# Tidying of the Vector engine's step semaphores and of the wait selection in the output projection

A Trainium2 kernel in raw Bass, reviewed for correctness before it was run.

## The reference

~~~python
import numpy as np
import jax
import jax.numpy as jnp
def _softmax(x, axis=-1):
    return jax.nn.softmax(x, axis=axis)
def _gelu(x):
    return jax.nn.gelu(x, approximate=True)
def _silu(x):
    return jax.nn.silu(x)
def _sigmoid(x):
    return jax.nn.sigmoid(x)
def _layernorm(x, axis=-1, eps=1e-05):
    m = jnp.mean(x, axis=axis, keepdims=True)
    v = jnp.var(x, axis=axis, keepdims=True)
    return (x - m) / jnp.sqrt(v + eps)
def _scatter_add(tgt, idx, src, axis=0):
    return tgt.at[idx].add(src)
def _segment_sum(src, seg, n):
    return jax.ops.segment_sum(src, seg, n)
kernel_name = 'mk_xattn_seq_d1_seqx_r2_51e4e8'
def setup_inputs(seed: int=0):
    np.random.seed(seed)
    _w = jnp.asarray
    def _rec_inputs():
        import jax
        import jax.numpy as jnp
        _rk = jax.random.key(seed)
        x = -0.0001548 + 1 * jax.random.normal(jax.random.fold_in(_rk, 1), (4, 2048, 640), jnp.float32)
        _lenS = 2048 - jax.random.randint(jax.random.fold_in(_rk, 7), (4,), 0, max(1, 2048 // 4) + 1, jnp.int32)
        _lenS2 = 154 - jax.random.randint(jax.random.fold_in(_rk, 8), (4,), 0, max(1, 154 // 4) + 1, jnp.int32)
        _ctx_768P = jax.random.normal(jax.random.fold_in(_rk, 11), (4, 16, 384), jnp.float32)
        _ctx_768c = jax.random.dirichlet(jax.random.fold_in(_rk, 511), 0.3 * jnp.ones((16,), jnp.float32), (4, 154))
        _ctx_768t = jnp.einsum('bsk,bkd->bsd', _ctx_768c, _ctx_768P)
        _ctx_768t = _ctx_768t * jax.lax.rsqrt(jnp.mean(jnp.square(_ctx_768t)) + 1e-12) * 0.953939
        ctx_768 = 0.00141353 + 0.998943 * (_ctx_768t + 0.3 * jax.random.normal(jax.random.fold_in(_rk, 611), (4, 154, 384), jnp.float32))
        return (x, ctx_768)
    x, ctx_768 = _rec_inputs()
    def _L0_xattn_setup():
        import jax, jax.numpy as jnp
        import numpy as np
        HEADS = 8
        NUM_TOKENS = 4
        CROSS_ATTENTION_DIM = 384
        def _mha(q, k, v, heads=HEADS):
            B, Sq, H = q.shape
            Sk = k.shape[1]
            d = H // heads
            qh = q.reshape(B, Sq, heads, d).transpose(0, 2, 1, 3)
            kh = k.reshape(B, Sk, heads, d).transpose(0, 2, 1, 3)
            vh = v.reshape(B, Sk, heads, d).transpose(0, 2, 1, 3)
            scores = jnp.einsum('bhqd,bhkd->bhqk', qh, kh) * jnp.asarray(d, q.dtype) ** (-0.5)
            probs = jax.nn.softmax(scores, axis=-1)
            out = jnp.einsum('bhqk,bhkd->bhqd', probs, vh)
            return out.transpose(0, 2, 1, 3).reshape(B, Sq, H)
        key = jax.random.key(seed)
        ks = jax.random.split(key, 10)
        B, S, H, CAD, T = (4, 512, 640, CROSS_ATTENTION_DIM, NUM_TOKENS)
        sc = 0.02
        return {'hidden_states': jax.random.normal(ks[0], (B, S, H), jnp.float32), 'encoder_hidden_states': jax.random.normal(ks[1], (B, 77 + T, CAD), jnp.float32), 'Wq': jax.random.normal(ks[2], (H, H), jnp.float32) * sc, 'Wk': jax.random.normal(ks[3], (CAD, H), jnp.float32) * sc, 'Wv': jax.random.normal(ks[4], (CAD, H), jnp.float32) * sc, 'Wq_ca': jax.random.normal(ks[5], (T, H), jnp.float32) * sc, 'Wk_ca': jax.random.normal(ks[6], (CAD, H), jnp.float32) * sc, 'Wv_ca': jax.random.normal(ks[7], (CAD, H), jnp.float32) * sc, 'Wout': jax.random.normal(ks[8], (H, H), jnp.float32) * sc, 'b_out': jnp.zeros((H,), jnp.float32)}
    _L0_xattn_all = _L0_xattn_setup()
    _L0_xattn_in = {k: v for k, v in _L0_xattn_all.items() if k in ('Wq', 'Wk', 'Wv', 'Wq_ca', 'Wk_ca', 'Wv_ca', 'Wout', 'b_out')}
    del _L0_xattn_all
    return {'x': x, 'ctx_768': ctx_768, 'L0_xattn_Wq': _L0_xattn_in['Wq'], 'L0_xattn_Wk': _L0_xattn_in['Wk'], 'L0_xattn_Wv': _L0_xattn_in['Wv'], 'L0_xattn_Wq_ca': _L0_xattn_in['Wq_ca'], 'L0_xattn_Wk_ca': _L0_xattn_in['Wk_ca'], 'L0_xattn_Wv_ca': _L0_xattn_in['Wv_ca'], 'L0_xattn_Wout': _L0_xattn_in['Wout'], 'L0_xattn_b_out': _L0_xattn_in['b_out']}
def reference(x, ctx_768, L0_xattn_Wq, L0_xattn_Wk, L0_xattn_Wv, L0_xattn_Wq_ca, L0_xattn_Wk_ca, L0_xattn_Wv_ca, L0_xattn_Wout, L0_xattn_b_out):
    import jax
    import jax.numpy as jnp
    def _L0_xattn_ref(hidden_states, encoder_hidden_states, Wq, Wk, Wv, Wq_ca, Wk_ca, Wv_ca, Wout, b_out):
        import jax, jax.numpy as jnp
        import numpy as np
        HEADS = 8
        NUM_TOKENS = 4
        CROSS_ATTENTION_DIM = 384
        def _mha(q, k, v, heads=HEADS):
            B, Sq, H = q.shape
            Sk = k.shape[1]
            d = H // heads
            qh = q.reshape(B, Sq, heads, d).transpose(0, 2, 1, 3)
            kh = k.reshape(B, Sk, heads, d).transpose(0, 2, 1, 3)
            vh = v.reshape(B, Sk, heads, d).transpose(0, 2, 1, 3)
            scores = jnp.einsum('bhqd,bhkd->bhqk', qh, kh) * jnp.asarray(d, q.dtype) ** (-0.5)
            probs = jax.nn.softmax(scores, axis=-1)
            out = jnp.einsum('bhqk,bhkd->bhqd', probs, vh)
            return out.transpose(0, 2, 1, 3).reshape(B, Sq, H)
        residual = hidden_states
        unet_size = residual.shape[1]
        end_pos = encoder_hidden_states.shape[1] - NUM_TOKENS
        enc = encoder_hidden_states[:, :end_pos, :]
        ca = encoder_hidden_states[:, end_pos:, :]
        query = hidden_states @ Wq
        keyt = enc @ Wk
        valt = enc @ Wv
        hs = _mha(query, keyt, valt)
        ca_q1 = jnp.einsum('btc,th->bch', ca, Wq_ca)
        indices = np.linspace(0, CROSS_ATTENTION_DIM - 1, unet_size).astype(np.int64)
        ca_q1 = ca_q1[:, indices, :]
        ca_hs1 = _mha(ca_q1, residual, residual)
        ca_q2 = ca_hs1 @ Wq
        ca_k2 = ca @ Wk_ca
        ca_v2 = ca @ Wv_ca
        ca_hs2 = _mha(ca_q2, ca_k2, ca_v2)
        out = hs + ca_hs2
        out = out @ Wout + b_out
        out = out + residual
        return out
    x = _L0_xattn_ref(x, ctx_768, L0_xattn_Wq, L0_xattn_Wk, L0_xattn_Wv, L0_xattn_Wq_ca, L0_xattn_Wk_ca, L0_xattn_Wv_ca, L0_xattn_Wout, L0_xattn_b_out)
    return x
_drawn_inputs = setup_inputs
def setup_inputs(seed=0):
    import zlib
    import numpy as np
    out = dict(_drawn_inputs(seed))
    spreads = {'L0_xattn_b_out': (0.0, 0.1)}
    factors = {'L0_xattn_Wq': 8.0, 'L0_xattn_Wk': 8.0, 'L0_xattn_Wq_ca': 8.0, 'L0_xattn_Wk_ca': 8.0}
    for name, (base, spread) in spreads.items():
        noise = np.random.default_rng([zlib.crc32(name.encode()), seed]).standard_normal(out[name].shape)
        drawn = base * np.exp(spread * noise) if base else spread * noise
        out[name] = jnp.asarray(drawn.astype(out[name].dtype))
    for name, factor in factors.items():
        out[name] = (out[name] * factor).astype(out[name].dtype)
    return out
~~~

## The kernel before

This version passed the check below.

Parts that the change does not touch are left out, as marked.

~~~python
from contextlib import ExitStack
import numpy as np
import concourse.bass as bass
from concourse import mybir
F32 = mybir.dt.float32
F32R = mybir.dt.float32r
ACT = mybir.ActivationFunctionType
ALU = mybir.AluOpType
AX_X = mybir.AxisListType.X
B, S, HID = 4, 2048, 640
HEADS, DH = 8, 80
CAD, TOK, CTX = 384, 4, 154
KEYS = CTX - TOK
SCALE = float(DH) ** -0.5
P = 128
KT = HID // P
CT = CAD // P
CHUNK = 512
CHUNKS = S // CHUNK
ST = CHUNK // P
NST = S // P
VW = DH + 1
REM = KEYS - P
GRP = 4
HT = HEADS * TOK
HALF = HID // 2
BH = B * HT
ROW_OF = np.linspace(0, CAD - 1, S).astype(np.int64)
WIN0 = [int(ROW_OF[CHUNK * i]) for i in range(CHUNKS)]
WIN = max(int(ROW_OF[CHUNK * i + CHUNK - 1]) - WIN0[i] + 1 for i in range(CHUNKS))
TILE_HEADS = [[h for h in range(HEADS) if h * DH < (j + 1) * P and (h + 1) * DH > j * P] for j in range(KT)]
PAIRS = [(j, h) for j in range(KT) for h in TILE_HEADS[j]]
PAIR_AT = {jh: n for n, jh in enumerate(PAIRS)}
BANK_HEADS = [[0, 1, 2], [3, 4, 5], [6, 7]]
# ... lines 35 to 42 left out
RUNS = score_runs()
SLOTS = S // P
def turns():
    order = [("x", 0, kt) for kt in range(KT)] + [("q", 0, j) for j in range(KT)] + [("gather", 0)]
    for s in range(SLOTS):
        c, t = divmod(s, ST)
        ahead = c + 1 < CHUNKS
        if t == ST - 1 and ahead:
            order += [("q", c + 1, j) for j in range(KT)]
        order += [("p", s, part) for part in range(3)]
# ... lines 53 to 58 left out
    for name in order:
        bank = name[2] if name[0] == "o" else 1 - bank
        use[name] = (bank, used[bank], copied[bank])
        used[bank] += 1
        copied[bank] += name[0] != "o"
    return use, used, copied
X_EARLY = [[], [0], [2], []]
X_LATE = [[], [1], [3, 4], []]
GATHER_AT = 1
T_USE, T_USED, T_COPIED = turns()
T_HIGH = {}
# ... lines 70 to 72 left out
T_HIGHS = len(T_HIGH)
START = 1
GX = CHUNKS * KT
GX_BANKS = 4
GX_LAG = 3
def constants():
# ... lines 79 to 95 left out
    spread = np.tile(np.eye(TOK, dtype=np.float32), (1, 3 * HEADS))
    return {"spread": spread, "ident": ident, "head_of": head_of, "block_of": block_of, "pick": pick, "rem_of": rem_of,
            "last_row": last_row, "hi_lo": hi_lo}
class Steps:
    def __init__(self, eng, sem, rounds, per_round):
        self.eng, self.sem, self.base, self.per_round, self.n = eng, sem, rounds * per_round, per_round, 0
    def done(self, instruction):
        instruction.then_inc(self.sem, 1)
        self.n += 1
        self.eng.wait_ge(self.sem, self.base + self.n)
    def close(self):
        assert self.n == self.per_round, (self.n, self.per_round)
def cross_attention(nc, x, ctx, Wq, Wk, Wv, Wq_ca, Wk_ca, Wv_ca, Wout, b_out,
                    c_ident, c_head_of, c_block_of, c_pick, c_rem_of, c_last_row, c_hi_lo, c_spread, out):
    with ExitStack() as stack:
        def sb(name, shape, dt=F32):
            return stack.enter_context(nc.sbuf_tensor(name, shape, dt))
        def sem(name):
            return stack.enter_context(nc.semaphore(name))
# ... lines 115 to 123 left out
        wg_h, wg_l = sb("wg_h", [P, KT, 3 * HT], F32R), sb("wg_l", [P, KT, 3 * HT], F32R)
        m2 = sb("m2", [VW, HEADS, B, HT + 1])
        vw2_b = sb("vw2_b", [3 * HT + 2, HID], F32R)
        vw2_all = nc.dram_tensor("vw2_all", (3, B * HT, HID), F32, kind="Internal").ap()
        xc = sb("xc", [P, 2 * ST, HID])
        xt_h, xt_l = sb("xt_h", [P, KT, CHUNK], F32R), sb("xt_l", [P, KT, CHUNK], F32R)
        cawork = sb("cawork", [P, 2 * NST * VW + 4 * CAD])
        xh = cawork[:, 0:2 * NST * VW].rearrange("p (k s v) -> p k s v", k=2, s=NST)
        caw = cawork[:, 2 * NST * VW:].rearrange("p (k c) -> p k c", k=4)
        wk = cawork[:, 0:CT * HID].rearrange("p (k n) -> p k n", k=CT)
        wv = cawork[:, CT * HID:2 * CT * HID].rearrange("p (k n) -> p k n", k=CT)
        ca_rows4 = sb("ca_rows4", [TOK, CAD])
        ca_all = sb("ca_all", [3 * HT, CAD], F32R)
        ca_head = sb("ca_head", [3 * HT + 1, 2, CAD], F32R)
        hsu = sb("hsu", [P, 2, CAD])
        ctx_in = hsu
        enc_t = sb("enc_t", [P, CT, KEYS])
        unit_max = sb("unit_max", [P, 2, 2 * CT])
        row_max = sb("row_max", [P, 2, CT])
        z_rec = sb("z_rec", [WIN, CHUNKS])
        z_norm = sb("z_norm", [WIN, CHUNKS, HT])
        s2 = sb("s2", [WIN, CHUNKS, HT])
        s2_max = sb("s2_max", [WIN, CHUNKS * HEADS])
        p2 = sb("p2", [WIN, CHUNKS, HT])
        p2_rep = sb("p2_rep", [WIN, CHUNKS, 3, HT])
        p2_chunk = sb("p2_chunk", [WIN, 3 * HT])
        pick = sb("pick", [WIN, CHUNK])
        p2_rows = sb("p2_rows", [3 * HT + 2, 2, CHUNK], F32R)
        keys_h, keys_l = sb("keys_h", [P, len(PAIRS), KEYS], F32R), sb("keys_l", [P, len(PAIRS), KEYS], F32R)
        v_main = sb("v_main", [P, HEADS, VW])
        v_rem = sb("v_rem", [GRP * REM, 2, GRP, VW])
        v_tail = sb("v_tail", [REM, HID])
        qt_h, qt_l = sb("qt_h", [P, KT, CHUNK], F32R), sb("qt_l", [P, KT, CHUNK], F32R)
        g = qt_l[0:3 * HT + 1, 0:CHUNKS, :].rearrange("p j s -> p (j s)")
        o_norm = sb("o_norm", [P, HID])
        probs = sb("probs", [P, HEADS, KEYS])
        probs_rem = sb("probs_rem", [P, HEADS, REM])
        probs_t = sb("probs_t", [P, HEADS + 2, P])
        neg_max = sb("neg_max", [P, 2, HEADS])
        o_rec = sb("o_rec", [P, HEADS])
        ot_h, ot_l = sb("ot_h", [P, 2, HID], F32R), sb("ot_l", [P, 2, HID], F32R)
        o_tile = sb("o_tile", [P, 2, HID])
        stage_w = xc[:, 0:KT, :]
        wq_t = [xc[:, KT + j, :] for j in range(3)] + [o_norm[:, :], probs_t[:, 5:10, :].rearrange("p a b -> p (a b)")]
        vw2_h, vw2_l = ot_h[:, 0, :], ot_l[:, 0, :]
        m2_rows = o_tile[:, 1, :]
        k2_bd = probs_t[:, 0:KT, :]
        wqca_in, bias_in, ca_rows = o_tile[0:TOK, 0, :], o_tile[3 * HT:3 * HT + 2, 0, :], o_tile[0:B * TOK, 1, 0:CAD]
        bias_tmp = o_tile[3 * HT:3 * HT + 2, 1, :]
        probs_flat = probs[:, :, :].rearrange("p a b -> p (a b)")
        small_n, kv2_n = CT * B * TOK + KT * TOK, 2 * KT * B * TOK
        small_t = probs_flat[:, 0:small_n]
        ca_t = small_t[:, 0:CT * B * TOK].rearrange("p (k n) -> p k n", k=CT)
        wqca_t = small_t[:, CT * B * TOK:].rearrange("p (k n) -> p k n", k=KT)
        kv2_t = probs_flat[:, small_n:small_n + kv2_n].rearrange("p (a j n) -> p a j n", a=2, j=KT)
        wg_full = probs_flat[:, small_n + kv2_n:small_n + kv2_n + KT * HT].rearrange("p (k n) -> p k n", k=KT)
        v2_at = small_n + kv2_n + KT * HT
        v2_bd = probs_flat[:, v2_at:v2_at + KT * BH].rearrange("p (k n) -> p k n", k=KT)
        ps_t = stack.enter_context(nc.psum_tensor("ps_t", [P, 2, 512], F32))
        ps_s = stack.enter_context(nc.psum_tensor("ps_s", [P, 3, 512], F32))
        ps_w = stack.enter_context(nc.psum_tensor("ps_w", [P, 3, 512], F32))
        ps_t_flat = ps_t[:, :, :].rearrange("p a b -> p (a b)")
        ps_s_flat = ps_s[:, :, :].rearrange("p a b -> p (a b)")
        ps_w_flat = ps_w[:, :, :].rearrange("p a b -> p (a b)")
        su_in, su_wq_in, su_wout_in = sem("su_in"), sem("su_wq_in"), sem("su_wout_in")
        su_turned, kv2_full, m2_rows_full, vw2_full, m2_full = (
            sem("su_turned"), sem("kv2_full"), sem("m2_rows_full"), sem("vw2_full"), sem("m2_full"))
        su_turned_ready, kv2_ready, m2_rows_ready, vw2_ready, m2_ready, wo_ready = (
            sem("su_turned_ready"), sem("kv2_ready"), sem("m2_rows_ready"), sem("vw2_ready"), sem("m2_ready"),
            sem("wo_ready"))
        dve_setup, dve_batch, dve_head, dve_p2, dve_tile = (
            sem("dve_setup"), sem("dve_batch"), sem("dve_head"), sem("dve_p2"), sem("dve_tile"))
        kv_in, enc_full, enc_ready, kv_full, keys_ready, vals_ready, v_rem_in = (
            sem("kv_in"), sem("enc_full"), sem("enc_ready"), sem("kv_full"), sem("keys_ready"),
            sem("vals_ready"), sem("v_rem_in"))
        ones_set = sem("ones_set")
        xc_in = [sem("xc_in0"), sem("xc_in1")]
        gx_turned, gx_high, gx_low, gx_used, g_high, g_ready = (
            sem("gx_turned"), sem("gx_high"), sem("gx_low"), sem("gx_used"), sem("g_high"), sem("g_ready"))
        ca_ready, keys_high = sem("ca_ready"), sem("keys_high")
        xh_in = [sem("xh_in0"), sem("xh_in1")]
        head_set, max_full, max_free, rmax_ready, rmax_t, head_ready = (
            sem("head_set"), sem("max_full"), sem("max_free"), sem("rmax_ready"), sem("rmax_t"), sem("head_ready"))
        sc_full, w_ready, w_used, hsu_ready, z_full, z_free = (
            sem("sc_full"), sem("w_ready"), sem("w_used"), sem("hsu_ready"), sem("z_full"),
            sem("z_free"))
        z_rec_ready, s2_added = sem("z_rec_ready"), sem("s2_added")
        s2_ready, e2_ready, p2_ready = sem("s2_ready"), sem("e2_ready"), sem("p2_ready")
        pick_in, p2c_ready = sem("pick_in"), sem("p2c_ready")
        vw2_out, vw2_in, t_high = sem("vw2_out"), sem("vw2_in"), sem("t_high")
        t_full, t_free = [sem("t_full0"), sem("t_full1")], [sem("t_free0"), sem("t_free1")]
        s_full, nmax_ready, p_ready, rem_ready = sem("s_full"), sem("nmax_ready"), sem("p_ready"), sem("rem_ready")
        ov_full, on_ready, ot_high, ot_low, y_full, ya_ready, y_ready = (
            sem("ov_full"), sem("on_ready"), sem("ot_high"), sem("ot_low"), sem("y_full"),
            sem("ya_ready"), sem("y_ready"))
        stored = [sem("stored0"), sem("stored1")]
        x_rows = x.rearrange("b (c t p) n -> (b c) p t n", t=ST, p=P)
        x_heads = x.rearrange("b (s p) n -> b p s n", p=P)
        out_rows = out.rearrange("b (n p) h -> (b n) p h", p=P)
        SETUP_LOADS = 15
        KV_LOADS = 5
        block = stack.enter_context(nc.Block())
        def bank_of(use):
            return T_USE[use][0]
        def filled(b, use):
            return b * T_USED[T_USE[use][0]] + T_USE[use][1] + 1
        def before(b, use):
            return START + b * T_COPIED[T_USE[use][0]] + T_USE[use][2]
        def copied(b, use):
            return before(b, use) + 1
        gx_banks = [ps_t[:, 0, :], ps_t[:, 1, :], ps_s[:, 2, :], ps_w[:, 1, :]]
        g_banks = [ps_w[0:3 * HT, 0, :], ps_w[0:3 * HT, 2, :]]
        @block.sync
        def _(sp):
            sp.dma_start(ident[:, :], c_ident).then_inc(su_wq_in, 16)
            sp.dma_start(stage_w, Wq.rearrange("(k p) n -> p k n", p=P)).then_inc(su_wq_in, 16)
            sp.dma_start(wk, Wk_ca.rearrange("(k p) n -> p k n", p=P)).then_inc(su_in, 16)
            sp.dma_start(wv, Wv_ca.rearrange("(k p) n -> p k n", p=P)).then_inc(su_in, 16)
            sp.wait_ge(kv2_ready, 1)
            sp.dma_start(stage_w, Wout.rearrange("(k p) n -> p k n", p=P)).then_inc(su_wout_in, 16)
            with sp.Fori(0, B) as b:
                sp.wait_ge(s2_ready, START + b)
                sp.dma_start(wk, Wk.rearrange("(k p) n -> p k n", p=P)).then_inc(kv_in, 16)
                sp.dma_start(wv, Wv.rearrange("(k p) n -> p k n", p=P)).then_inc(kv_in, 16)
                sp.dma_start(ctx_in[:, 0, :], ctx[bass.ds(b, 1), 0:P, :].rearrange("a p n -> p (a n)")).then_inc(kv_in, 16)
                sp.dma_start(ctx_in[0:REM, 1, :],
                             ctx[bass.ds(b, 1), P:KEYS, :].rearrange("a p n -> p (a n)")).then_inc(kv_in, 16)
                sp.dma_start(ca_rows4[:, :],
                             ctx[bass.ds(b, 1), KEYS:CTX, :].rearrange("a p n -> p (a n)")).then_inc(kv_in, 16)
                def load_x(i, k):
                    sp.dma_start(xc[:, k * ST:(k + 1) * ST, :],
                                 x_rows[bass.ds(b * CHUNKS + i, 1)].rearrange("a p t n -> p (a t) n")).then_inc(xc_in[k], 16)
                def load_head(h, k):
                    sp.dma_start(xh[:, k, :, 0:DH],
                                 x_heads[bass.ds(b, 1), :, :, bass.ds(h * DH, DH)].rearrange("a p s d -> p (a s) d")).then_inc(xh_in[k], 16)
                sp.wait_ge(y_ready, START + b * NST)
                sp.wait_ge(wo_ready, 1)
                load_x(0, 0)
                load_x(1, 1)
                for i in range(2, CHUNKS):
                    sp.wait_ge(gx_turned, b * GX + (i - 1) * KT)
                    load_x(i, i % 2)
# ... lines 266 to 290 left out
        def _(pe):
# ... lines 292 to 324 left out
            pe.wait_ge(kv2_ready, 1)
            for half in range(2):
                for j in range(KT):
                    last = mm(ps_s[:, half, 0:HALF], k2_bd[:, j, :], wq_t[j][:, half * HALF:(half + 1) * HALF], j == 0, j == KT - 1)
            last.then_inc(m2_rows_full, 1)
            pe.wait_ge(su_wout_in, 16)
            for half in range(2):
                for j in range(KT):
                    last = mm(ps_t[:, half, 0:HALF], v2_bd[:, j, :], stage_w[:, j, half * HALF:(half + 1) * HALF], j == 0, j == KT - 1)
            last.then_inc(vw2_full, 1)
            pe.wait_ge(m2_rows_ready, 1)
# ... lines 336 to 344 left out
            with pe.Fori(0, B) as b:
# ... lines 346 to 352 left out
                for j in range(KT):
                    for c in range(CT):
                        mm(ps_s[:, j // 3, j % 3 * KEYS:(j % 3 + 1) * KEYS], wk[:, c, j * P:(j + 1) * P],
                           enc_t[:, c, :], c == 0, c == CT - 1)
                for half in range(2):
                    cols = slice(half * HALF, (half + 1) * HALF)
                    tail = (ps_s[0:REM, 2, 0:HALF], ps_t[0:REM, 1, 0:HALF])[half]
                    for c in range(CT):
                        mm(ps_w[:, half, 0:HALF], enc_t[:, c, 0:P], wv[:, c, cols], c == 0, c == CT - 1)
                    for c in range(CT):
                        mm(tail, enc_t[:, c, P:KEYS], wv[:, c, cols], c == 0, c == CT - 1)
                mm(ps_w[0:3 * HT, 2, 0:CAD], spread[:, :], ca_rows4[:, :], True, True).then_inc(kv_full, 1)
                pe.wait_ge(vals_ready, b + 1)
                for m in range(GX + GX_LAG):
# ... lines 367 to 373 left out
                    if m >= GX_LAG:
                        i, kt = divmod(m - GX_LAG, KT)
                        pe.wait_ge(gx_low, b * GX + m - GX_LAG + 1)
                        if kt == 0 and i == 1:
                            pe.wait_ge(ca_ready, b + 1)
                        if kt == 0 and i > 1:
                            pe.wait_ge(g_ready, b * CHUNKS + i - 1)
                        mm3(g_banks[i % 2], wg_h[:, kt, :], wg_l[:, kt, :], xt_h[:, kt, :], xt_l[:, kt, :], kt == 0,
                            kt == KT - 1).then_inc(gx_used, 1)
                def max_unit(h, k, u):
                    c, half = u // 2, u % 2
                    if not (isinstance(h, int) and h == 0 and u < 2):
                        pe.wait_ge(max_free, (b * HEADS + h) * 2 * CT + u - 1)
                    dst = ps_t if half else ps_s
                    for m in range(2):
                        s0 = (half * 2 + m) * 512
                        last = mm(dst[:, m, :], ca_head[0:3 * HT, k, c * P:(c + 1) * P], g[0:3 * HT, s0:s0 + 512], True, True)
                    last.then_inc(max_full, 1)
                def turn_max(h, k):
                    pe.wait_ge(rmax_ready, b * HEADS + h + 1)
                    pe.wait_ge(z_free, START + b * HEADS + (h - 1 if not isinstance(h, int) or h else 0))
                    for c in range(CT):
                        last = nc.tensor.transpose(ps_w[0:1, 2, c * P:(c + 1) * P], row_max[:, k, c:c + 1], ident[:, :])
                    last.then_inc(rmax_t, 1)
                def weights_sum(h, k):
                    pe.wait_ge(hsu_ready, START + b * HEADS + h + 1)
                    pe.wait_ge(z_free, START + b * HEADS + h)
                    for w in range(CHUNKS):
                        last = mm(ps_w[0:WIN, 2, w * (HT + 1):(w + 1) * (HT + 1)], hsu[0:VW, k, WIN0[w]:WIN0[w] + WIN],
                                  m2[:, h, b, :] if isinstance(h, int) and isinstance(b, int) else
                                  m2[:, bass.ds(h, 1), bass.ds(b, 1), :].rearrange("p a c n -> p (a c n)"), True, True)
                    last.then_inc(z_full, 1)
                def scores(h, k, st):
                    mm(ps_w[:, st % 2, 0:CAD], g[:, st * P:(st + 1) * P], ca_head[:, k, :], True, True).then_inc(sc_full, 1)
                def head(h, k, first, last_one):
                    hh = b * HEADS + h
                    if not last_one:
                        pe.wait_ge(head_set, hh + 2)
                        max_unit(h + 1, 1 - k, 0)
                        max_unit(h + 1, 1 - k, 1)
                    pe.wait_ge(xh_in[k], 16 * (b * (HEADS // 2) + (h // 2 if isinstance(h, int) else hp) + 1))
                    for st in range(NST):
                        pe.wait_ge(w_ready, hh * NST + st + 1)
# ... lines 417 to 419 left out
                        if st + 2 < NST:
                            scores(h, k, st + 2)
                        if st == 3 and not first:
                            weights_sum(h - 1, 1 - k)
                        if not last_one:
                            if st % 2 == 0 and 0 < st < 10:
                                max_unit(h + 1, 1 - k, st // 2 + 1)
                            if st == 12:
# ... lines 428 to 452 left out
                tile0, chunk0 = b * SLOTS, b * CHUNKS
                def turn_for_q(c, kts):
                    if 0 in kts:
                        pe.wait_ge(xc_in[c % 2], 16 * (b * CHUNKS + 2 + c // 2 + 1))
                    for kt in kts:
                        use = ("x", c, kt)
                        pe.wait_ge(t_free[bank_of(use)], before(b, use))
                        turn_x(c % 2, kt, ps_t[:, bank_of(use), :], t_full[bank_of(use)])
                def queries(c):
                    if c:
                        pe.wait_ge(ot_low, tile0 + c * ST - 1)
                    for j in range(KT):
                        use = ("q", c, j)
                        if j == 0:
                            pe.wait_ge(t_free[bank_of(use)], before(b, use))
                            pe.wait_ge(t_free[1 - bank_of(use)], before(b, ("q", c, 1)))
                        elif j > 1:
                            pe.wait_ge(t_free[bank_of(use)], before(b, use))
                        cols = slice(j * P, (j + 1) * P)
                        for kt in range(KT):
                            last = mm3(ps_t[:, bank_of(use), :], wq_h[:, kt, cols], wq_l[:, kt, cols], xt_h[:, kt, :],
                                       xt_l[:, kt, :], kt == 0, kt == KT - 1)
                        last.then_inc(t_full[bank_of(use)], 1)
                def gather(c):
                    use = ("gather", c)
                    pe.wait_ge(pick_in, 16 * (chunk0 + c + 1))
                    pe.wait_ge(p2c_ready, chunk0 + c + 1)
                    pe.wait_ge(t_free[bank_of(use)], before(b, use))
                    mm(ps_t[0:3 * HT, bank_of(use), :], p2_chunk[:, :], pick[:, :], True, True).then_inc(t_full[bank_of(use)], 1)
                def tile_scores(s):
                    c, t = divmod(s, ST)
                    if s:
                        pe.wait_ge(p_ready, tile0 + s)
                    seen = None
                    for bank, j, h0, hs in RUNS:
                        if t == 0:
                            pe.wait_ge(t_free[bank_of(("q", c, j))], copied(b, ("q", c, j)))
                        c0 = (h0 - BANK_HEADS[bank][0]) * KEYS
                        at = PAIR_AT[(j, h0)]
                        rows = slice(t * P, (t + 1) * P)
                        last = mm3(ps_s[:, bank, c0:c0 + hs * KEYS], qt_h[:, j, rows], qt_l[:, j, rows],
                                   keys_h[:, at:at + hs, :].rearrange("p h k -> p (h k)"),
                                   keys_l[:, at:at + hs, :].rearrange("p h k -> p (h k)"), bank != seen, True)
                        seen = bank
                    last.then_inc(s_full, 1)
                def turn_weights(s, parts):
                    if parts[0] == 0:
                        if s:
                            pe.wait_ge(ot_low, tile0 + s)
                        pe.wait_ge(p_ready, tile0 + s + 1)
                    else:
                        pe.wait_ge(rem_ready, tile0 + s + 1)
                    for part in parts:
                        use = ("p", s, part)
                        bank = bank_of(use)
                        pe.wait_ge(t_free[bank], before(b, use))
                        if part < 2:
                            for q in range(GRP):
                                last = turned(ps_t[:, bank, q * P:(q + 1) * P], probs[:, GRP * part + q, 0:P])
                        else:
                            for r in range(2):
                                last = turned(ps_t[0:GRP * REM, bank, r * P:(r + 1) * P],
                                              probs_rem[:, GRP * r:GRP * (r + 1), :].rearrange("p q k -> p (q k)"))
                        last.then_inc(t_full[bank], 1)
                def values(s):
                    banks = (2, 0)
                    for r in range(2):
                        use = ("p", s, r)
                        pe.wait_ge(t_free[bank_of(use)], copied(b, use))
                        if r == 1:
                            pe.wait_ge(ya_ready, START + tile0 + s)
                        for q in range(GRP):
                            h = GRP * r + q
                            mm(ps_w[:, banks[r], q * VW:(q + 1) * VW], probs_t[:, h, :], v_main[:, h, :], q == 0, False)
                    use = ("p", s, 2)
                    pe.wait_ge(t_free[bank_of(use)], copied(b, use))
                    for r in range(2):
                        mm(ps_w[:, banks[r], 0:GRP * VW], probs_t[0:GRP * REM, HEADS + r, :],
                           v_rem[:, r, :, :].rearrange("p q v -> p (q v)"), False, True).then_inc(ov_full, 1)
                def turn_o(s):
                    pe.wait_ge(on_ready, tile0 + s + 1)
                    for bank in range(2):
                        pe.wait_ge(t_free[bank], before(b, ("o", s, bank)))
                    for j in range(KT):
                        last = turned(ps_t_flat[:, j * P:(j + 1) * P], o_norm[:, j * P:(j + 1) * P])
                        if j in (3, 4):
                            last.then_inc(t_full[j - 3], 1)
                def project(s, half, kts=range(KT)):
                    c, t = divmod(s, ST)
                    if kts[0]:
                        pass
                    elif half == 0:
                        pe.wait_ge(ot_low, tile0 + s + 1)
                        if t == 0:
                            pe.wait_ge(t_free[bank_of(("gather", c))], copied(b, ("gather", c)))
                    else:
                        pe.wait_ge(y_ready, START + tile0 + s)
                    cols = slice(half * HALF, (half + 1) * HALF)
                    for kt in kts:
                        rows = slice(kt * P, (kt + 1) * P)
                        mm3(ps_w[:, half, 0:HALF], ot_h[:, s % 2, rows], ot_l[:, s % 2, rows], wo_h[:, kt, cols],
                            wo_l[:, kt, cols], kt == 0, False)
                    if kts[-1] == KT - 1:
                        mm(ps_w[:, half, 0:HALF], p2_rows[:, c % 2, t * P:(t + 1) * P], vw2_b[:, cols], False,
                           True).then_inc(y_full, 1)
                turn_for_q(0, range(KT))
                queries(0)
                gather(0)
                tile_scores(0)
                pe.wait_ge(vw2_in, 16 * 3 * (b + 1))
                for s in range(SLOTS):
                    c, t = divmod(s, ST)
                    if s + 1 < SLOTS:
                        if t == ST - 1:
                            queries(c + 1)
                        tile_scores(s + 1)
                    turn_weights(s, (0, 1))
                    if s:
                        project(s - 1, 0)
                    turn_weights(s, (2,))
                    if c + 1 < CHUNKS:
                        turn_for_q(c + 1, X_EARLY[t])
                    values(s)
                    if c + 1 < CHUNKS:
                        turn_for_q(c + 1, X_LATE[t])
                        if t == GATHER_AT:
                            gather(c + 1)
                    if s:
                        project(s - 1, 1, range(0, 2))
                    turn_o(s)
                    if s:
                        project(s - 1, 1, range(2, KT))
                project(SLOTS - 1, 0)
                project(SLOTS - 1, 1)
        @block.scalar
        def _(act):
            copy, exp = ACT.Copy, ACT.Exp
            for dst, src in (
                (o_tile[0:TOK, 0, :], Wq_ca), (head_of[:, :, :], c_head_of), (block_of[:, :], c_block_of),
                (rem_of[:, :], c_rem_of), (last_row[:, :], c_last_row),
                (hi_lo[3 * HT:3 * HT + 2, :], c_hi_lo), (spread[:, :], c_spread),
                (bias_in[0:1, :], b_out.rearrange("(a n) -> a n", a=1)),
                (bias_in[1:2, :], b_out.rearrange("(a n) -> a n", a=1)),
            ):
                act.dma_start(dst, src).then_inc(su_in, 16)
            for b in range(B):
                act.dma_start(o_tile[b * TOK:(b + 1) * TOK, 1, 0:CAD], ctx[b, KEYS:CTX, :]).then_inc(su_in, 16)
            act.wait_ge(vw2_ready, 1)
            for r, part in enumerate((vw2_h, vw2_l, vw2_h)):
                act.dma_start(vw2_all[r], part.bitcast(F32)).then_inc(vw2_out, 16)
            with act.Fori(0, B) as b:
                act.wait_ge(enc_full, b + 1)
                nc.scalar.activation(enc_t[:, :, :].rearrange("p c k -> p (c k)"), ps_t[:, 0, 0:CT * KEYS], copy).then_inc(enc_ready, 1)
                act.wait_ge(kv_full, b + 1)
                for half in range(2):
                    nc.scalar.activation(v_main[:, half * GRP:(half + 1) * GRP, 0:DH],
                                         ps_w[:, half, 0:HALF].rearrange("p (h d) -> p h d", h=GRP), copy)
                    tail = (ps_s[0:REM, 2, 0:HALF], ps_t[0:REM, 1, 0:HALF])[half]
                    last = nc.scalar.activation(v_tail[:, half * HALF:(half + 1) * HALF], tail, copy)
                last.then_inc(vals_ready, 1)
                def g_high_part(i):
                    act.wait_ge(gx_used, b * GX + (i + 1) * KT)
                    nc.scalar.activation(g[0:3 * HT, i * CHUNK:(i + 1) * CHUNK], g_banks[i % 2], copy).then_inc(g_high, 1)
                for m in range(GX):
                    i, kt = divmod(m, KT)
                    act.wait_ge(gx_turned, b * GX + m + 1)
                    if i:
                        act.wait_ge(gx_used, b * GX + m - KT + 1)
                    nc.scalar.activation(xt_h[:, kt, :], gx_banks[m % GX_BANKS], copy).then_inc(gx_high, 1)
                    if i and kt == GX_LAG:
                        g_high_part(i - 1)
                g_high_part(CHUNKS - 1)
# ... lines 625 to 627 left out
                def head(h, k, first):
                    hh = b * HEADS + h
                    for st in range(NST):
                        if st == 1 and not first:
                            copy_sums(h - 1, 1 - k)
                        act.wait_ge(sc_full, START + hh * NST + st + 1)
# ... lines 634 to 669 left out
                for s in range(SLOTS):
                    c, t = divmod(s, ST)
                    if t == ST - 1 and c + 1 < CHUNKS:
                        for j in range(KT):
                            high(qt_h[:, j, :], ("q", c + 1, j))
# ... lines 675 to 694 left out
        def _(dve):
            v = nc.vector
            steps = Steps(dve, dve_setup, 0, 0)
            for started in (s2_ready, y_ready, ya_ready, z_free, hsu_ready, sc_full, *t_free, *stored):
                dve.sem_inc(started, START)
# ... lines 700 to 739 left out
            dve.wait_ge(m2_rows_full, 1)
            for half in range(2):
                last = v.tensor_copy(m2_rows[:, half * HALF:(half + 1) * HALF], ps_s[:, half, 0:HALF])
            last.then_inc(m2_rows_ready, 1)
            dve.wait_ge(vw2_full, 1)
# ... lines 745 to 755 left out
            with dve.Fori(0, B) as b:
                dve.wait_ge(kv_full, b + 1)
                steps = Steps(dve, dve_batch, b, 1)
                v.memset(g[3 * HT:3 * HT + 1, :].bitcast(F32), 1.0)
                v.memset(xh[:, :, :, DH:VW], 1.0).then_inc(ones_set, 1)
# ... lines 761 to 770 left out
                for m in range(GX):
# ... lines 772 to 777 left out
                    if 1 <= m <= len(PAIRS):
# ... lines 779 to 782 left out
                        if m == len(PAIRS):
                            last.then_inc(keys_ready, 1)
                    if i and kt == GX_LAG:
                        g_low_part(i - 1)
                g_low_part(CHUNKS - 1)
                def set_head(h, k):
                    v.tensor_scalar(ca_head[0:3 * HT, k, :], ca_all[:, :],
                                    block_of[:, bass.ds(h, 1)] if not isinstance(h, int) else block_of[:, h:h + 1],
                                    None, ALU.mult).then_inc(head_set, 1)
                def maxima(h, k, adding=None):
                    first = (b * HEADS + h) * 2 * CT
                    for u in range(2 * CT):
                        if u == 3 and adding is not None:
                            add_head(adding)
                        dve.wait_ge(max_full, first + u + 1)
                        src = ps_t if u % 2 else ps_s
                        v.tensor_reduce(unit_max[:, k, u:u + 1], src[:, 0:2, :], mybir.AxisListType.XY, ALU.max).then_inc(max_free, 1)
                    dve.wait_ge(max_free, first + 2 * CT)
# ... lines 801 to 803 left out
                def add_head(h):
# ... lines 805 to 808 left out
                    dve.wait_ge(z_rec_ready, hh + 1)
                    first = isinstance(h, int) and h == 0
                    v.tensor_tensor((s2 if first else z_norm)[:, :, :], z[:, :, 0:HT],
                                    z_rec[:, :].unsqueeze(2).broadcast_to([WIN, CHUNKS, HT]), ALU.mult).then_inc(z_free, 1)
                    dve.wait_ge(z_free, START + hh + 1)
# ... lines 814 to 817 left out
                def head(h, k, first):
                    dve.wait_ge(sc_full, START + (b * HEADS + h) * NST)
                    set_head(h + 1, 1 - k)
                    maxima(h + 1, 1 - k, None if first else h - 1)
                set_head(0, 0)
                maxima(0, 0)
# ... lines 824 to 831 left out
                dve.wait_ge(s2_added, (b + 1) * (HEADS - 1))
                steps = Steps(dve, dve_p2, b, 4)
                by_head = lambda a: a[:, :, :].rearrange("p w (h t) -> p (w h) t", t=TOK)
                spread_t = s2_max[:, :].unsqueeze(2).broadcast_to([WIN, CHUNKS * HEADS, TOK])
# ... lines 836 to 845 left out
                tile0 = b * SLOTS
                steps = Steps(dve, dve_tile, b, CHUNKS + 3 * SLOTS)
                dve.wait_ge(p2_ready, b + 1)
                def low(dst, high_part, use):
# ... lines 850 to 875 left out
                def normalise(s):
                    for r in range(2):
                        dve.wait_ge(ov_full, (tile0 + s) * 2 + r + 1)
                        o = ps_w[:, 2 if r == 0 else 0, 0:GRP * VW].rearrange("p (q v) -> p q v", q=GRP)
                        steps.done(v.reciprocal(o_rec[:, r * GRP:(r + 1) * GRP], o[:, :, DH]))
                        last = v.tensor_tensor(o_norm[:, r * HALF:(r + 1) * HALF].rearrange("p (q d) -> p q d", q=GRP),
                                               o[:, :, 0:DH],
                                               o_rec[:, r * GRP:(r + 1) * GRP].unsqueeze(2).broadcast_to([P, GRP, DH]), ALU.mult)
                    last.then_inc(on_ready, 1)
                def add_rows(s, half):
                    c, t = divmod(s, ST)
                    if half == 0:
                        dve.wait_ge(stored[s % 2], START + 16 * (b * (SLOTS // 2) + s // 2))
                    dve.wait_ge(y_full, (tile0 + s) * 2 + half + 1)
                    cols = slice(half * HALF, (half + 1) * HALF)
                    v.tensor_tensor(o_tile[:, s % 2, cols], ps_w[:, half, 0:HALF], xc[:, c % 2 * ST + t, cols],
                                    ALU.add).then_inc((ya_ready, y_ready)[half], 1)
                pick_window(0)
                for kt in range(KT):
# ... lines 895 to 899 left out
                for s in range(SLOTS):
                    c, t = divmod(s, ST)
                    remaining(s)
                    if t == ST - 1 and c + 1 < CHUNKS:
                        for j in range(KT):
                            low(qt_l[:, j, :], qt_h[:, j, :], ("q", c + 1, j))
# ... lines 906 to 928 left out
_INS = ["x", "ctx_768", "L0_xattn_Wq", "L0_xattn_Wk", "L0_xattn_Wv", "L0_xattn_Wq_ca", "L0_xattn_Wk_ca",
        "L0_xattn_Wv_ca", "L0_xattn_Wout", "L0_xattn_b_out"]
_CONSTS = ["ident", "head_of", "block_of", "pick", "rem_of", "last_row", "hi_lo", "spread"]
def kernel(**inputs):
# ... lines 933 to 937 left out
    for name, a in [(n, inputs[n]) for n in _INS] + [(n, consts[n]) for n in _CONSTS]:
        a = np.ascontiguousarray(a)
        arrays[f"in_{name}_dram"] = a
        args.append(nc.dram_tensor(f"in_{name}_dram", a.shape, mybir.dt.from_np(a.dtype), kind="ExternalInput").ap())
    out = nc.dram_tensor("out_dram", (B, S, HID), F32, kind="ExternalOutput").ap()
# ... lines 943 to 946 left out
~~~

## The change

The change cleans up the cross-attention kernel without altering its schedule. It drops the `dve_head` semaphore, since the per-head Vector work is ordered by `z_rec_ready`, `s2_added`, `z_free` and `max_free`. It also rewrites the branch at the top of `project` so that each wait is chosen by an explicit condition on the first k-tile and the half. The tensor engine should issue the same waits and matmuls as before.

~~~diff
--- before.py
+++ after.py
@@ -190,10 +190,10 @@
             sem("su_turned"), sem("kv2_full"), sem("m2_rows_full"), sem("vw2_full"), sem("m2_full"))
         su_turned_ready, kv2_ready, m2_rows_ready, vw2_ready, m2_ready, wo_ready = (
             sem("su_turned_ready"), sem("kv2_ready"), sem("m2_rows_ready"), sem("vw2_ready"), sem("m2_ready"),
             sem("wo_ready"))
-        dve_setup, dve_batch, dve_head, dve_p2, dve_tile = (
-            sem("dve_setup"), sem("dve_batch"), sem("dve_head"), sem("dve_p2"), sem("dve_tile"))
+        dve_setup, dve_batch, dve_p2, dve_tile = (
+            sem("dve_setup"), sem("dve_batch"), sem("dve_p2"), sem("dve_tile"))
         kv_in, enc_full, enc_ready, kv_full, keys_ready, vals_ready, v_rem_in = (
             sem("kv_in"), sem("enc_full"), sem("enc_ready"), sem("kv_full"), sem("keys_ready"),
             sem("vals_ready"), sem("v_rem_in"))
         ones_set = sem("ones_set")
@@ -538,15 +538,13 @@
                         if j in (3, 4):
                             last.then_inc(t_full[j - 3], 1)
                 def project(s, half, kts=range(KT)):
                     c, t = divmod(s, ST)
-                    if kts[0]:
-                        pass
-                    elif half == 0:
+                    if kts[0] == 0 and half == 0:
                         pe.wait_ge(ot_low, tile0 + s + 1)
                         if t == 0:
                             pe.wait_ge(t_free[bank_of(("gather", c))], copied(b, ("gather", c)))
-                    else:
+                    if kts[0] == 0 and half == 1:
                         pe.wait_ge(y_ready, START + tile0 + s)
                     cols = slice(half * HALF, (half + 1) * HALF)
                     for kt in kts:
                         rows = slice(kt * P, (kt + 1) * P)
~~~

## The check

The check is the build for the chip, then a run in the instruction-level simulator with its race detector on. The run must end, and the outputs must be finite and agree with the reference within bounds. The ways it can end:

A. it passes
B. a data race: two accesses to the same memory (SBUF, PSUM or DRAM) that nothing orders, a PSUM bank conflict among them
C. a semaphore race: a wait that different increments can meet, or an increment or clear that is not ordered with a wait and can change what the wait sees
D. deadlock or hang: instructions wait on each other for ever, whether the build finds the cycle, the simulator stops, or the run times out
E. NaN or inf turns up in an output or on the way
F. wrong values: finite, but they differ from the reference by more than the check allows
G. a read of memory that was never written or still holds another tile's data, or an access out of bounds
H. the build refuses the kernel: no space, an operand or instruction that the hardware rules do not allow, or a check of the builder such as low-precision accumulation
I. the chip stops the program with an error

## The review, before the run

The diff has two parts: a semaphore is no longer allocated, and the branch at the head of `project` is restated. The version before passed, so the question is whether the emitted program differs and whether the Python still resolves.

**`project`, case by case.** `kts` is always a `range`, so `kts[0]` is a Python int. `half` is only 0 or 1 at every call.
- `project(s - 1, 0)`: `kts[0]` is 0. Before, this took the `elif half == 0` branch. Now the first `if` matches and the second does not. It waits on `ot_low`, plus `t_free` at `t == 0`, as before.
- `project(s - 1, 1, range(0, 2))`: `kts[0]` is 0 and `half` is 1. Only the second `if` fires: `pe.wait_ge(y_ready, START + tile0 + s)`, as before.
- `project(s - 1, 1, range(2, KT))`: `kts[0]` is 2. Before, this was `pass`. Now both conditions are false, so there is still no wait.
- `project(SLOTS - 1, 0)` and `project(SLOTS - 1, 1)` use the default `range(KT)` and match the first two cases.

The two conditions exclude each other, so turning `elif`/`else` into two `if`s cannot fire both.

**Bank order behind those waits.**
- ps_w bank 0 holds second-half values, then projection half 0. `project(s-1, 0)` needs `ot_low` at `tile0 + s`. That follows `on_ready`, which follows the read in `normalise(s-1)`.
- `values(s)` then overwrites bank 0 only after `pe.wait_ge(ya_ready, START + tile0 + s)`, which means `add_rows(s-1, 0)` has finished.
- ps_w bank 1 holds projection half 1, guarded by `y_ready` at `START + tile0 + s`. That is START plus all earlier tiles, so the previous `add_rows(..., 1)` has read the bank.
- The half-1 accumulation is split around `turn_o(s)`, which writes only `ps_t_flat`. Nothing clears bank 1 between the parts, and the start flag `kt == 0` occurs only in the first part.
- `y_full` is incremented only when `kts[-1] == KT - 1`, so twice per tile, half 0 then half 1. This matches `(tile0 + s) * 2 + half + 1`.

**Semaphore removal.** Tuple arity is right: four names and four `sem(...)` calls. Roughly 78 semaphores are declared in the visible code, so one fewer is no space concern, and names are bound individually, so no value moves to another semaphore. The START loop lists `s2_ready, y_ready, ya_ready, z_free, hsu_ready, sc_full, *t_free, *stored`; `dve_head` is not among them.

**Remaining uses of `dve_head`.** This deserves the least trust, because parts of the Vector block are omitted. A surviving reference would raise a NameError when the kernel is built.
- The visible `Steps` take `dve_setup`, `dve_batch`, `dve_p2` and `dve_tile`, never `dve_head`.
- The per-head code orders itself by other semaphores. `add_head` has `dve.wait_ge(z_rec_ready, hh + 1)`, then `.then_inc(z_free, 1)` with `dve.wait_ge(z_free, START + hh + 1)`. The phase closes with `dve.wait_ge(s2_added, (b + 1) * (HEADS - 1))`.
- `maxima` uses `max_free` and `rmax_ready`.
- These named semaphores cover the same-engine dependencies of `add_head` in the head phase: the reciprocal, the scaling and the sum. The hidden stretches there are three or four lines around those waits, plus the loop over heads, which leaves little room for a `Steps(dve, dve_head, ...)`.

**Everything else.** Shapes, dtypes, DMAs, PSUM flags and numerics are unchanged. No wait or increment in the visible code is added, dropped or moved, so no new race, deadlock or uninitialised read can arise unless a hidden line used the semaphore.

Chances: A 96%, B 0.5%, C 0.5%, D 0.5%, E 0.2%, F 0.5%, G 0.2%, H 1.5%, I 0.1%.

Forecast: A.

## The result

The version passed the check.

## Which parts matter

Each of these was run through the same check:

- the change without its part at lines 194 to 195 (from `dve_setup, dve_batch, dve_head, dve_p2, dve_tile = (`) of the kernel before: passed the check
- the change without its part at lines 542 to 544 (from `if kts[0]:`) of the kernel before: passed the check
- the change without its part at lines 548 to 548 (from `else:`) of the kernel before: passed the check

## Why

Across all calls of `project` in the code, the change leaves the tensor engine's waits as they were. It also removes a semaphore that nothing run in the build refers to.

**The three forms of `project`.** `kts` is always a `range`, and `half` is 0 or 1.
- With `project(s - 1, 0)` the old code took `elif half == 0:`. Now `if kts[0] == 0 and half == 0:` matches and the second `if` does not.
- With `project(s - 1, 1, range(0, 2))` the old code took `else:`. Now only `if kts[0] == 0 and half == 1:` matches.
- With `project(s - 1, 1, range(2, KT))` the old code took `pass`. Now `kts[0]` is 2 and neither condition holds.

The two tail calls use the default `range(KT)` and behave as the first two cases. No call has `half == 0` with a range that starts past 0.

**What the kept waits protect.** `pe.wait_ge(ot_low, tile0 + s + 1)` stands before the reads of `ot_h` and `ot_l`. It also puts half 0's write to bank 0 of `ps_w` after `normalise` has read that bank, because `ot_low` for a tile follows `on_ready`. `pe.wait_ge(y_ready, START + tile0 + s)` puts half 1's write to bank 1 after `add_rows` of the tile before.

In the tail, the last wait on `ya_ready` covers only half 0 of tile `SLOTS - 2`. The `y_ready` wait is therefore the only visible order between bank 1's last read and its next write. Losing it there could leave the tensor engine writing a bank that the Vector engine still reads (not run; the Vector engine's order of `add_rows` is partly in lines left out).

A count one too high would hang (not run). In code order, the waiter at the top of `project(s, 1)` comes before the `then_inc(y_full, 1)` that closes it. `add_rows(s, 1)` needs that increment before it can raise `y_ready`.

**The parts left out.**
- Keeping the old `if kts[0]: pass` head passed, as both spellings choose the same branch.
- Keeping `else:` after the new first condition passed, although it is not the same program: the `range(2, KT)` call then waits on `y_ready` too. That wait asks for `START + tile0 + s` with the same `s` as the `range(0, 2)` call earlier in the trip. The count only grows, so the wait is already met. This shows that the old `pass` only saved an instruction.
- Keeping `dve_head` passed as well, so declaring it does no harm.

**The removed semaphore.** The new tuple has four names and four `sem(...)` calls. A remaining use of `dve_head` on any path run while building would have raised a NameError, and the version built and ran to the end. `dve_head` is not in the list that receives `START`.

**What is not settled.** A use in a function that is never called would not show. The runs do not show what the per-head steps once did with `dve_head`, nor whether the `y_ready` wait is itself needed, in the loop or in the tail.

## On a chip

The change adds no instruction and moves none, by the code shown, so a run on a chip would meet the same program as before, apart from one semaphore fewer. The rule that bears on these waits is the one for PSUM banks: the Trainium skill's "PSUM — Partial Sum Buffer" says that two engines in one bank and quadrant at once raise an error, and here the tensor engine's waits on `on_ready`, `ot_low`, `ya_ready` and `y_ready`, with the Vector engine's on `ov_full` and `y_full`, are what the visible code uses to keep these two engines apart in `ps_w` during this phase. No chip run is shown.

## The review in hindsight

The review was right, and the deciding step was the table of calls: it took each `kts` and `half` that the code really passes and found the same wait in the old and new branches, with "both conditions are false, so there is still no wait" for the split second half.

One argument was weak. For the removed semaphore it said the left-out stretches leave "little room for a `Steps(dve, dve_head, ...)`". Such a line takes one line, so the size of a gap proves nothing. The claim about what the named semaphores cover in the head phase is an inference from the visible waits as well. The build settled that no path it ran still uses the name.

The review also did not note that the wait it found absent in the `range(2, KT)` call would have been harmless if present, as the run with `else:` kept shows.

## What to carry to other kernels

When a branch that selects waits is rewritten, list every argument tuple that the callers pass and compare the waits issued for each, before and after. A wait that the same engine has already passed, repeated later for the same or a lower count of a semaphore that only grows, is already met and cannot block, as in the run with `else:` kept; the same wait on another engine is not covered by this. When a semaphore's declaration goes, search the whole file for its name rather than judge by what the visible lines seem to need; a build that completes covers only the paths it ran.
